# Moving the second half of the output gate from VectorE to GpSimd and spreading the transposes and the output projection over several pipeline steps

A Trainium2 kernel in raw Bass, reviewed for correctness before it was run.

## The reference

~~~python
import numpy as np
import jax
import jax.numpy as jnp
def _softmax(x, axis=-1):
    return jax.nn.softmax(x, axis=axis)
def _gelu(x):
    return jax.nn.gelu(x, approximate=True)
def _silu(x):
    return jax.nn.silu(x)
def _sigmoid(x):
    return jax.nn.sigmoid(x)
def _layernorm(x, axis=-1, eps=1e-05):
    m = jnp.mean(x, axis=axis, keepdims=True)
    v = jnp.var(x, axis=axis, keepdims=True)
    return (x - m) / jnp.sqrt(v + eps)
def _scatter_add(tgt, idx, src, axis=0):
    return tgt.at[idx].add(src)
def _segment_sum(src, seg, n):
    return jax.ops.segment_sum(src, seg, n)
kernel_name = 'mk_seq_postln_d1_jaxref_r8_3d908b'
def setup_inputs(seed: int=0):
    np.random.seed(seed)
    _w = jnp.asarray
    def _L0_attn_setup():
        import jax, jax.numpy as jnp
        import numpy as np
        B, L, D_MODEL = (4, 256, 128)
        D_INNER = 2 * D_MODEL
        D_STATE = 64
        D_CONV = 4
        DT_RANK = D_MODEL // 16
        def _mamba_block(x, ln_w, ln_b, W_in, conv_w, conv_b, W_xproj, W_dt, b_dt, A_log, D, W_out):
            residual = x
            mu = jnp.mean(x, axis=-1, keepdims=True)
            var = jnp.mean(jnp.square(x - mu), axis=-1, keepdims=True)
            xn = (x - mu) * jax.lax.rsqrt(var + 1e-05) * ln_w + ln_b
            xz = xn @ W_in
            xi, z = jnp.split(xz, 2, axis=-1)
            xc = jnp.transpose(xi, (0, 2, 1))
            xc = jax.lax.conv_general_dilated(xc, conv_w, window_strides=(1,), padding=[(D_CONV - 1, 0)], feature_group_count=D_INNER, dimension_numbers=('NCH', 'OIH', 'NCH'))
            xc = jnp.transpose(xc, (0, 2, 1)) + conv_b
            u = jax.nn.silu(xc)
            x_dbl = u @ W_xproj
            dt_r = x_dbl[..., :DT_RANK]
            Bm = x_dbl[..., DT_RANK:DT_RANK + D_STATE]
            Cm = x_dbl[..., DT_RANK + D_STATE:]
            delta = jax.nn.softplus(dt_r @ W_dt + b_dt)
            A = -jnp.exp(A_log)
            def step(h, inputs):
                d_t, B_t, C_t, u_t = inputs
                dA = jnp.exp(d_t[:, :, None] * A)
                h = h * dA + (d_t * u_t)[:, :, None] * B_t[:, None, :]
                y_t = jnp.einsum('bdn,bn->bd', h, C_t)
                return (h, y_t)
            h0 = jnp.zeros((x.shape[0], D_INNER, D_STATE), x.dtype)
            seq = (jnp.transpose(delta, (1, 0, 2)), jnp.transpose(Bm, (1, 0, 2)), jnp.transpose(Cm, (1, 0, 2)), jnp.transpose(u, (1, 0, 2)))
            _, ys = jax.lax.scan(step, h0, seq)
            y = jnp.transpose(ys, (1, 0, 2)) + u * D
            y = y * jax.nn.silu(z)
            out = y @ W_out
            return residual + out
        key = jax.random.key(seed)
        ks = jax.random.split(key, 10)
        inp = {}
        inp['x'] = jax.random.normal(ks[0], (B, L, D_MODEL), dtype=jnp.float32)
        inp['ln_w'] = jnp.ones((D_MODEL,), jnp.float32)
        inp['ln_b'] = jnp.zeros((D_MODEL,), jnp.float32)
        inp['W_in'] = jax.random.normal(ks[1], (D_MODEL, 2 * D_INNER), jnp.float32) / np.sqrt(D_MODEL)
        inp['conv_w'] = jax.random.normal(ks[2], (D_INNER, 1, D_CONV), jnp.float32) / np.sqrt(D_CONV)
        inp['conv_b'] = jax.random.normal(ks[3], (D_INNER,), jnp.float32) * 0.01
        inp['W_xproj'] = jax.random.normal(ks[4], (D_INNER, DT_RANK + 2 * D_STATE), jnp.float32) / np.sqrt(D_INNER)
        inp['W_dt'] = jax.random.normal(ks[5], (DT_RANK, D_INNER), jnp.float32) / np.sqrt(DT_RANK)
        inp['b_dt'] = jax.random.normal(ks[6], (D_INNER,), jnp.float32) * 0.1 - 4.0
        inp['A_log'] = jnp.log(jnp.broadcast_to(jnp.arange(1, D_STATE + 1, dtype=jnp.float32), (D_INNER, D_STATE)))
        inp['D'] = jnp.ones((D_INNER,), jnp.float32)
        inp['W_out'] = jax.random.normal(ks[7], (D_INNER, D_MODEL), jnp.float32) / np.sqrt(D_INNER)
        return inp
    _L0_attn_in = _L0_attn_setup()
    def _L0_ffn_setup():
        import jax, jax.numpy as jnp
        import numpy as np
        L, E, H, F, K = (4, 4, 128, 512, 2)
        B, S = (4, 256)
        EPS = 1e-05
        def _moe_layer(x, rw, rb, g, b, w1, b1, w2, b2):
            logits = jnp.einsum('bsh,he->bse', x, rw) + rb
            probs = jax.nn.softmax(logits, axis=-1)
            vals, idx = jax.lax.top_k(probs, K)
            vals = vals / vals.sum(axis=-1, keepdims=True)
            mu = x.mean(axis=-1, keepdims=True)
            xc = x - mu
            xhat = xc * jax.lax.rsqrt((xc * xc).mean(axis=-1, keepdims=True) + EPS)
            xe = xhat[None] * g[:, None, None, :] + b[:, None, None, :]
            h = jax.nn.gelu(jnp.einsum('ebsh,ehf->ebsf', xe, w1) + b1[:, None, None, :], approximate=False)
            y = jnp.einsum('ebsf,efh->ebsh', h, w2) + b2[:, None, None, :]
            expert_out = x[None] + y
            comb = jnp.einsum('bsk,bske->bse', vals, jax.nn.one_hot(idx, E, dtype=x.dtype))
            return jnp.einsum('bse,ebsh->bsh', comb, expert_out)
        key = jax.random.key(seed)
        ks = jax.random.split(key, 4)
        return {'hidden_states': jax.random.normal(ks[0], (B, S, H), jnp.float32), 'router_w': 0.02 * jax.random.normal(ks[1], (L, H, E), jnp.float32), 'router_b': jnp.zeros((L, E), jnp.float32), 'ln_g': jnp.ones((L, E, H), jnp.float32), 'ln_b': jnp.zeros((L, E, H), jnp.float32), 'w1': 0.02 * jax.random.normal(ks[2], (L, E, H, F), jnp.float32), 'b1': jnp.zeros((L, E, F), jnp.float32), 'w2': 0.02 * jax.random.normal(ks[3], (L, E, F, H), jnp.float32), 'b2': jnp.zeros((L, E, H), jnp.float32)}
    _L0_ffn_in = _L0_ffn_setup()
    _d = {'L0_attn_x': _L0_attn_in['x'], 'L0_attn_ln_w': _L0_attn_in['ln_w'], 'L0_attn_ln_b': _L0_attn_in['ln_b'], 'L0_attn_W_in': _L0_attn_in['W_in'], 'L0_attn_conv_w': _L0_attn_in['conv_w'], 'L0_attn_conv_b': _L0_attn_in['conv_b'], 'L0_attn_W_xproj': _L0_attn_in['W_xproj'], 'L0_attn_W_dt': _L0_attn_in['W_dt'], 'L0_attn_b_dt': _L0_attn_in['b_dt'], 'L0_attn_A_log': _L0_attn_in['A_log'], 'L0_attn_D': _L0_attn_in['D'], 'L0_attn_W_out': _L0_attn_in['W_out'], 'L0_ffn_router_w': _L0_ffn_in['router_w'], 'L0_ffn_router_b': _L0_ffn_in['router_b'], 'L0_ffn_ln_g': _L0_ffn_in['ln_g'], 'L0_ffn_ln_b': _L0_ffn_in['ln_b'], 'L0_ffn_w1': _L0_ffn_in['w1'], 'L0_ffn_b1': _L0_ffn_in['b1'], 'L0_ffn_w2': _L0_ffn_in['w2'], 'L0_ffn_b2': _L0_ffn_in['b2']}
    _x0 = _d['L0_attn_x']
    _d['L0_attn_x'] = jax.random.normal(jax.random.fold_in(jax.random.key(seed), 1), (4, 1024, 128), dtype=_x0.dtype)
    del _x0
    return _d
def reference(L0_attn_x, L0_attn_ln_w, L0_attn_ln_b, L0_attn_W_in, L0_attn_conv_w, L0_attn_conv_b, L0_attn_W_xproj, L0_attn_W_dt, L0_attn_b_dt, L0_attn_A_log, L0_attn_D, L0_attn_W_out, L0_ffn_router_w, L0_ffn_router_b, L0_ffn_ln_g, L0_ffn_ln_b, L0_ffn_w1, L0_ffn_b1, L0_ffn_w2, L0_ffn_b2):
    def _L0_attn_ref(x, ln_w, ln_b, W_in, conv_w, conv_b, W_xproj, W_dt, b_dt, A_log, D, W_out):
        import jax, jax.numpy as jnp
        import numpy as np
        B, L, D_MODEL = (4, 256, 128)
        D_INNER = 2 * D_MODEL
        D_STATE = 64
        D_CONV = 4
        DT_RANK = D_MODEL // 16
        def _mamba_block(x, ln_w, ln_b, W_in, conv_w, conv_b, W_xproj, W_dt, b_dt, A_log, D, W_out):
            residual = x
            mu = jnp.mean(x, axis=-1, keepdims=True)
            var = jnp.mean(jnp.square(x - mu), axis=-1, keepdims=True)
            xn = (x - mu) * jax.lax.rsqrt(var + 1e-05) * ln_w + ln_b
            xz = xn @ W_in
            xi, z = jnp.split(xz, 2, axis=-1)
            xc = jnp.transpose(xi, (0, 2, 1))
            xc = jax.lax.conv_general_dilated(xc, conv_w, window_strides=(1,), padding=[(D_CONV - 1, 0)], feature_group_count=D_INNER, dimension_numbers=('NCH', 'OIH', 'NCH'))
            xc = jnp.transpose(xc, (0, 2, 1)) + conv_b
            u = jax.nn.silu(xc)
            x_dbl = u @ W_xproj
            dt_r = x_dbl[..., :DT_RANK]
            Bm = x_dbl[..., DT_RANK:DT_RANK + D_STATE]
            Cm = x_dbl[..., DT_RANK + D_STATE:]
            delta = jax.nn.softplus(dt_r @ W_dt + b_dt)
            A = -jnp.exp(A_log)
            def step(h, inputs):
                d_t, B_t, C_t, u_t = inputs
                dA = jnp.exp(d_t[:, :, None] * A)
                h = h * dA + (d_t * u_t)[:, :, None] * B_t[:, None, :]
                y_t = jnp.einsum('bdn,bn->bd', h, C_t)
                return (h, y_t)
            h0 = jnp.zeros((x.shape[0], D_INNER, D_STATE), x.dtype)
            seq = (jnp.transpose(delta, (1, 0, 2)), jnp.transpose(Bm, (1, 0, 2)), jnp.transpose(Cm, (1, 0, 2)), jnp.transpose(u, (1, 0, 2)))
            _, ys = jax.lax.scan(step, h0, seq)
            y = jnp.transpose(ys, (1, 0, 2)) + u * D
            y = y * jax.nn.silu(z)
            out = y @ W_out
            return residual + out
        return _mamba_block(x, ln_w, ln_b, W_in, conv_w, conv_b, W_xproj, W_dt, b_dt, A_log, D, W_out)
    def _L0_ffn_ref(hidden_states, router_w, router_b, ln_g, ln_b, w1, b1, w2, b2):
        import jax, jax.numpy as jnp
        import numpy as np
        L, E, H, F, K = (4, 4, 128, 512, 2)
        B, S = (4, 256)
        EPS = 1e-05
        def _moe_layer(x, rw, rb, g, b, w1, b1, w2, b2):
            logits = jnp.einsum('bsh,he->bse', x, rw) + rb
            probs = jax.nn.softmax(logits, axis=-1)
            vals, idx = jax.lax.top_k(probs, K)
            vals = vals / vals.sum(axis=-1, keepdims=True)
            mu = x.mean(axis=-1, keepdims=True)
            xc = x - mu
            xhat = xc * jax.lax.rsqrt((xc * xc).mean(axis=-1, keepdims=True) + EPS)
            xe = xhat[None] * g[:, None, None, :] + b[:, None, None, :]
            h = jax.nn.gelu(jnp.einsum('ebsh,ehf->ebsf', xe, w1) + b1[:, None, None, :], approximate=False)
            y = jnp.einsum('ebsf,efh->ebsh', h, w2) + b2[:, None, None, :]
            expert_out = x[None] + y
            comb = jnp.einsum('bsk,bske->bse', vals, jax.nn.one_hot(idx, E, dtype=x.dtype))
            return jnp.einsum('bse,ebsh->bsh', comb, expert_out)
        x = hidden_states
        for l in range(L):
            x = _moe_layer(x, router_w[l], router_b[l], ln_g[l], ln_b[l], w1[l], b1[l], w2[l], b2[l])
        return x
    x = L0_attn_x
    x = _layernorm(x + _L0_attn_ref(x, L0_attn_ln_w, L0_attn_ln_b, L0_attn_W_in, L0_attn_conv_w, L0_attn_conv_b, L0_attn_W_xproj, L0_attn_W_dt, L0_attn_b_dt, L0_attn_A_log, L0_attn_D, L0_attn_W_out), axis=-1)
    x = _layernorm(x + _L0_ffn_ref(x, L0_ffn_router_w, L0_ffn_router_b, L0_ffn_ln_g, L0_ffn_ln_b, L0_ffn_w1, L0_ffn_b1, L0_ffn_w2, L0_ffn_b2), axis=-1)
    return x
_drawn_inputs = setup_inputs
def setup_inputs(seed=0):
    import zlib
    import numpy as np
    out = dict(_drawn_inputs(seed))
    spreads = {'L0_attn_ln_w': (1.0, 0.2),
     'L0_attn_ln_b': (0.0, 0.1),
     'L0_attn_D': (1.0, 0.2),
     'L0_ffn_router_b': (0.0, 0.1),
     'L0_ffn_ln_g': (1.0, 0.6),
     'L0_ffn_ln_b': (0.0, 0.8),
     'L0_ffn_b1': (0.0, 0.437),
     'L0_ffn_b2': (0.0, 0.1)}
    factors = {'L0_attn_conv_b': 24.064,
     'L0_attn_b_dt': 64.0,
     'L0_attn_W_xproj': 8.0,
     'L0_attn_W_dt': 8.0}
    for name, (base, spread) in spreads.items():
        noise = np.random.default_rng([zlib.crc32(name.encode()), seed]).standard_normal(out[name].shape)
        drawn = base * np.exp(spread * noise) if base else spread * noise
        out[name] = jnp.asarray(drawn.astype(out[name].dtype))
    for name, factor in factors.items():
        out[name] = (out[name] * factor).astype(out[name].dtype)
    return out
~~~

## The kernel before

This version passed the check below.

Parts that the change does not touch are left out, as marked.

~~~python
from contextlib import ExitStack
import numpy as np
import concourse.bass as bass
from concourse import mybir
B, L, H = 4, 1024, 128
DI, N, R, KC = 256, 64, 8, 4
NL, E, F = 4, 4, 512
P = 128
HALVES = DI // P
BP = B // 2
TC = 128
NCH = BP * (L // TC)
DB = 128
NBLK = DI // DB
CB = 512 // TC
QD = 2 * CB
NQ = DB // QD
NP = DB // CB
PARTS = 3
RI = 16
ROWS = PARTS * 2 * RI
NRT = NP // RI
CPT = 4
SEG = TC + 1
TS = TC // 64
NT = NCH * TS
TT = 512
NIT = BP * (L // TT)
EPS = 1e-5
IBLK = 544
GT = 4
NG = NT // GT
SLOTS = NCH // BP + 1
def build(nc, x, vecs, chan, a_log, ident, sel, w_in, w_xproj, w_dt, w_out,
# ... lines 35 to 38 left out
    ALU = mybir.AluOpType
    ACT = mybir.ActivationFunctionType
    AX = mybir.AxisListType
    rows_d = nc.dram_tensor("rows_d", (NIT, 2, DI // 64, ROWS, CB, TT), bf16).ap()
    bc_d = nc.dram_tensor("bc_d", (NIT, 2, P, TT), fp32).ap()
    x1_d = nc.dram_tensor("x1_d", (NCH, P, TS, H), fp32).ap()
    u_d = nc.dram_tensor("u_d", (NIT, 2, DI, TT), fp32).ap()
    sz_d = nc.dram_tensor("sz_d", (NIT, 2, DI, TT), fp32).ap()
    ctx = ExitStack()
    with ctx:
        def sb(name, shape, dt=fp32):
            return ctx.enter_context(nc.sbuf_tensor(name, shape, dt))
        def sem(name):
            return ctx.enter_context(nc.semaphore(name))
        PS = ctx.enter_context(nc.psum_tensor("PS", [P, 8, 512], fp32))
# ... lines 54 to 66 left out
        ARENA = 36200
        arena = sb("arena", [P, ARENA])
        BEHIND = 11100
        with nc.sbuf_tensor("behind", [P, BEHIND], fp32) as behind:
# ... lines 71 to 119 left out
        G = take(HALVES, TS * P)
# ... lines 121 to 144 left out
        X = take(NT, H)
# ... lines 146 to 222 left out
        mult_done = sem("mult_done")
        scan_done = sem("scan_done")
        slot_ready = sem("slot_ready")
        carried = sem("carried")
        y_done = sem("y_done")
        evacuated = sem("evacuated")
        c_spread = sem("c_spread")
        bc_in = sem("bc_in")
        x1_out = sem("x1_out")
        x_in = sem("x_in")
        post_in = sem("post_in")
        post_t = sem("post_t")
        g_link = sem("g_link")
        g_done = sem("g_done")
        out_ready = sem("out_ready")
        p_link = sem("p_link")
        post_done = sem("post_done")
        f_g = sem("f_g")
        f_bp = sem("f_bp")
        f_bias = sem("f_bias")
        f_xhT = sem("f_xhT")
        f_xhTs = sem("f_xhTs")
        f_lg = sem("f_lg")
        f_link = sem("f_link")
        f_rt = sem("f_rt")
# ... lines 248 to 267 left out
        rows_in = [sem(f"rows_in{i}") for i in range(2)]
        f_w = [sem(f"f_w{i}") for i in range(2)]
        f_out = [sem(f"f_out{i}") for i in range(2)]
        CARRY0, Y0, EV0, POST0, FIN0, DU0, X0, LG0, XH0 = NBLK, 2, 2, 1, 1, 1, 16, 1, 1
        A_STORES = 2 * (2 + 1)
        ROW_STORES = 2 * PARTS * 2
        F_LOADS = 16 * (E + 1)
        FS0, FY0 = NG * E, 2 * NG * E
        P_LINKS = 3
        HIDDEN = (0, 1, 6)
        LEAD = 0
        P_SUM, SUM_PARTS, P_EVACUATE = 4, 24, 30
        P_TURN, Q_GATE, P_PROJECT, Q_STATS, P_STORE = 1, 2, 11, 6, 22
        block = ctx.enter_context(nc.Block())
        def run_layers(eng, begin, step):
            def layer(at_layer, following):
                step(at_layer, 0, 0, None, True)
                with eng.Fori(0, NG // 2 - 1) as g2:
                    for gp in range(2):
                        step(at_layer, g2 * 2 + gp + 1, 1 - gp, None, True)
                step(at_layer, NG - 1, 1, following, following is not None)
            begin((0, 0, 0))
            layer((0, 0, 0), (1, 0, 1))
            with eng.Fori(1, NL // 2) as l2:
                layer((l2 * 2 - 1, l2 - 1, 1), (l2 * 2, l2, 0))
# ... lines 293 to 296 left out
        def tokens(v, m, s):
            pair, c = m // (NCH // BP), m % (NCH // BP)
            return v[bass.ds(pair * 2, 2), bass.ds(c * TC + s * 64, 64), :].rearrange("b t h -> t b h")
        def load_bc(eng, m):
            for b in range(2):
                eng.dma_start(bc[N * b:N * b + N, bass.ds(m % 2 * 2 * TC, 2 * TC)].rearrange("n (i t) -> n i t", t=TC),
                              bc_d[m // CPT, b, :, bass.ds(m % CPT * TC, TC)].rearrange("(i n) t -> n i t", n=N)
                              ).then_inc(bc_in, 16)
        def load_rows(eng, m, kk):
            for v in range(2):
                for g in range(NRT):
                    eng.dma_start(rows[0:ROWS, kk, v * NRT + g, :].rearrange("r (j t) -> r j t", t=TC),
                                  rows_d[m // CPT, v, kk * NRT + g, :, :, bass.ds(m % CPT * TC, TC)]
                                  ).then_inc(rows_in[kk], 16)
        def seg(v):
            return v.rearrange("p (c s) -> p c s", s=SEG)
        def run_blocks(eng, emit, tail):
            emit(0, 0, 0, 0)
            for kk in range(1, NBLK):
                emit(0, kk, 1, 0)
            with eng.Fori(1, NCH) as m:
                for kk in range(NBLK):
                    emit(m, kk, 1, int(kk == 1))
            tail(NCH - 1)
        @block.sync
        def _(sp):
            def load_x(pair, half, bb):
                sp.dma_start(xt[:, bb], x[bass.ds(pair * 2 + bb, 1), half * TT:(half + 1) * TT, :]
                             .rearrange("b (s p) h -> p (b s) h", p=P)).then_inc(a_x[bb], 16)
            for bb in range(2):
                load_x(0, 0, bb)
            for dst, src in ((ident_s[:], ident), (sel_t[0:ROWS, :], sel), (vecs_s[:], vecs),
                             (chan_s[:], chan), (A_s[:], a_log),
                             (win_s, w_in), (wx_s, w_xproj.rearrange("(h p) n -> p h n", p=P)),
                             (wdt_s[0:R, :], w_dt), (wout_s[:], w_out.rearrange("(h p) n -> p h n", p=P)),
                             (rb_s[:], router_b), (g_s[:], ln_g), (lb_s[:], ln_b),
                             (b1_s[:], b1)):
                sp.dma_start(dst, src).then_inc(weights, 16)
            with sp.Fori(0, BP) as bp:
                for half in range(2):
# ... lines 337 to 352 left out
                    for bb in range(2):
                        sp.wait_ge(a_p3, 2 * it + bb + 3)
                        apart(sp)
                        for w in range(PARTS):
                            for gl in range(2):
                                r0 = w * 2 * RI + bb * RI
                                sp.dma_start(
                                    rows_d[it].rearrange("v (gh gl) r j t -> gl r j (v gh) t", gl=2)
                                    [gl, r0:r0 + RI].rearrange("i j q t -> (i j) q t"),
                                    part[bb][w][64 * gl:64 * gl + 64].rearrange("p v h t -> p (v h) t")
                                    ).then_inc(a_rows, 16)
            for bb in range(2):
# ... lines 365 to 368 left out
            sp.wait_ge(a_rows, NIT * 16 * ROW_STORES + 16)
            def emit(m, kk, before, post):
                blk = m * NBLK + kk
                if before:
# ... lines 373 to 389 left out
            run_blocks(sp, emit, lambda m: None)
            sp.wait_ge(y_done, NCH * NBLK - 1 + Y0)
            sp.wait_ge(carried, NCH * NBLK - 1 + CARRY0)
            sp.wait_ge(x1_out, 16 * (NCH - 1) + X0)
            chunks = lambda v, lo, hi: v.rearrange("p (m s) h -> p m (s h)", s=TS)[:, lo:hi]
# ... lines 395 to 419 left out
        def _(pool):
            nc.gpsimd.memset(xi[:, :, :, 0:KC - 1], 0.0).then_inc(a_pad, 1)
            nc.gpsimd.memset(carry[:], 0.0).then_inc(zeroed, 1)
            nc.gpsimd.memset(neg_half[:], -0.5).then_inc(zeroed, 1)
            nc.gpsimd.memset(euler[:], float(np.e)).then_inc(zeroed, 1)
            pool.wait_ge(zeroed, 3)
            def rsqrt(rs, asked, answered, count):
                pool.wait_ge(asked, count)
                nc.gpsimd.tensor_tensor(rs, rs, neg_half[:, 0:rs.shape[-1]], ALU.pow).then_inc(answered, 1)
                pool.wait_ge(answered, count)
                apart(pool)
# ... lines 431 to 436 left out
            pool.sem_inc(y_done, Y0)
            pool.sem_inc(evacuated, EV0)
            pool.sem_inc(post_done, POST0)
            pool.sem_inc(du_ready, DU0)
            pool.sem_inc(x1_out, X0)
            pool.sem_inc(post_t, 1)
            pool.sem_inc(f_lg, LG0)
            pool.sem_inc(f_x0, 1)
# ... lines 445 to 453 left out
            for bb in range(2):
                rsqrt(rs_a[:, bb], a_var, a_rs, bb + 1)
            nc.gpsimd.memset(dA, 0.0).then_inc(prepared, 1)
            pool.wait_ge(prepared, 3)
            nc.gpsimd.memset(cd, 0.0).then_inc(zeroed, 1)
            pool.wait_ge(zeroed, 4)
            with pool.Fori(0, BP) as bp:
                for half in range(2):
                    it = bp * 2 + half
                    for bb in range(2):
                        rsqrt(rs_a[:, bb], a_var, a_rs, 2 * it + bb + 3)
                    for bb in range(2):
                        pool.wait_ge(a_p2, 2 * it + bb + 1)
                        nc.gpsimd.tensor_tensor(part[bb][2], rest[:, bb], part[bb][1], ALU.subtract).then_inc(a_p3, 1)
            pool.wait_ge(a_p3, 2 * NIT + 2)
            pool.wait_ge(a_end, 4)
            def emit(m, kk, before, post):
                blk = m * NBLK + kk
                if kk == 1:
                    pool.wait_ge(y_done, blk - 1 + Y0)
                    pool.wait_ge(bc_in, 32 * (m + 1))
                    pool.wait_ge(carried, blk + CARRY0)
                    for b in range(2):
                        dst = cd[64 * b:64 * b + 64].rearrange("p g (i s) -> p g i s", s=34)[:, :, :, b]
                        src = bc[64 * b:64 * b + 64, bass.ds(m % 2 * 2 * TC + TC, TC)].rearrange(
                            "p (g i) -> p g i", i=16)
                        nc.gpsimd.tensor_copy(dst, src).then_inc(c_spread, 1)
                    pool.wait_ge(c_spread, 2 * m + 2)
                pool.wait_ge(carried, blk - NBLK + 1 + CARRY0)
                slot = m % (NCH // BP)
                for q in range(NQ):
                    if before or q > 1:
                        pool.wait_ge(scan_done, blk * NQ + q - 1)
                    nc.gpsimd.tensor_copy(seg(dB[:, q % 2])[:, :, 0],
                                          carry[:, slot, kk * DB + q * QD:kk * DB + (q + 1) * QD]
                                          ).then_inc(slot_ready, 1)
                    if post and q == Q_STATS + 2:
                        rsqrt(rs_m, p_var, p_rs, m)
                pool.wait_ge(scan_done, blk * NQ + NQ)
                nc.gpsimd.tensor_copy(carry[:, slot + 1, kk * DB:(kk + 1) * DB],
                                      seg(hb[:, kk])[:, :, TC]).then_inc(carried, 1)
            def prepare(l, pair, lp):
                pool.wait_ge(f_w[lp], F_LOADS * (pair + 1))
                if not isinstance(l, int) or l > 0:
                    pool.wait_ge(f_wp, E * l)
                for e in range(E):
                    nc.gpsimd.tensor_tensor(w1g[:, e], w1_s[:, lp, e],
                                            g_s[:, bass.ds(l * E + e, 1)].broadcast_to([P, F]), ALU.mult
                                            ).then_inc(f_g, 1)
            def tail(m):
                pool.wait_ge(y_done, NCH * NBLK - 1 + Y0)
                prepare(0, 0, 0)
                rsqrt(rs_m, p_var, p_rs, m + 1)
            run_blocks(pool, emit, tail)
            def stage_exp(n):
                pool.wait_ge(f_lg, n + 1 + LG0)
                nc.gpsimd.tensor_tensor(ex, euler[:].unsqueeze(2).broadcast_to([P, GT, E]), lgt, ALU.pow
                                        ).then_inc(f_rt, 1)
            def stage_scores(n, g, l):
                pool.wait_ge(f_sum, E * n + E)
                pool.wait_ge(f_lm, n + LG0)
                nc.gpsimd.tensor_tensor(scored, X[:, bass.ds(g * GT, GT), :].unsqueeze(2).broadcast_to([P, GT, E, H]),
                                        rw_s[:, bass.ds(l, 1)].broadcast_to([P, GT, E, H]), ALU.mult
                                        ).then_inc(f_scored, 1)
            def stage_bias(n, l, gp):
                pool.wait_ge(f_cw, n + 1)
                pool.wait_ge(f_yb, n + 1)
                nc.gpsimd.tensor_tensor(weighted, b2_s[:, bass.ds(l, 1)].broadcast_to([P, GT, E, H]),
                                        comb[:, gp].rearrange("p (s e) -> p s e", e=E).unsqueeze(3).broadcast_to(
                                            [P, GT, E, H]), ALU.mult).then_inc(f_weighted, 1)
            def begin(first_layer):
                pool.wait_ge(f_last, 1)
# ... lines 526 to 531 left out
            def step(layer, g, gp, new, more):
# ... lines 533 to 538 left out
                if more:
                    stage_exp(n + 1)
                    stage_bias(n + 1, new[0] if new else layer[0], 1 - gp)
                if isinstance(layer[0], int) and layer[0] == NL - 1 and not (isinstance(g, int) and g == 0):
                    rsqrt(rs_o, o_var, o_rs, g)
            run_layers(pool, begin, step)
            rsqrt(rs_o, o_var, o_rs, NG)
        @block.scalar
        def _(act):
            act.wait_ge(weights, 16 * 13)
            nc.scalar.activation(A_s[:], A_s[:], ACT.Exp).then_inc(a_start, 1)
            with act.Fori(0, BP) as bp:
                for half in range(2):
# ... lines 552 to 587 left out
                    for bb in range(2):
                        act.wait_ge(a_du, 2 * it + bb + 1)
                        nc.scalar.activation(part[bb][0], dd[:, bb], ACT.Identity).then_inc(a_p1, 1)
                    for bb in range(2):
                        act.wait_ge(a_rest, 2 * it + bb + 1)
                        nc.scalar.activation(part[bb][1], rest[:, bb], ACT.Identity).then_inc(a_p2, 1)
            load_bc(act, 0)
            load_rows(act, 0, 0)
# ... lines 596 to 598 left out
            def evacuate(m, kk):
                act.wait_ge(y_done, m * NBLK + kk + 1 + Y0)
                if kk == 0:
                    act.wait_ge(post_t, m + 1)
                nc.scalar.activation(ysb[:, :, kk * DB:(kk + 1) * DB],
                                     PS[:, 4 + kk, 0:TS * DB].rearrange("p (s d) -> p s d", d=DB),
                                     ACT.Identity).then_inc(evacuated, 1)
            def store_x1(m):
                act.wait_ge(post_done, m + 1 + POST0)
                act.dma_start(x1_d[m], x1c).then_inc(x1_out, 16)
            def emit(m, kk, before, post):
                blk = m * NBLK + kk
                for p in range(NP):
# ... lines 612 to 626 left out
            def tail(m):
                evacuate(m, NBLK - 1)
                act.wait_ge(carried, NCH * NBLK + CARRY0)
                act.dma_start(b2_s, b2.rearrange("p (l e h) -> p l e h", l=NL, e=E)).then_inc(b2_in, 16)
                store_x1(m)
# ... lines 632 to 646 left out
        def _(pe):
            pe.wait_ge(weights, 16 * 13)
            with pe.Fori(0, BP) as bp:
                for half in range(2):
                    it = bp * 2 + half
                    pe.wait_ge(a_rl, 2 * it + 2)
                    for bb in range(2):
                        pe.wait_ge(a_xn, 2 * it + bb + 1)
                        for s in range(4):
                            last = nc.tensor.transpose(PS[:, 4 * bb + 3, s * P:(s + 1) * P], xn[:, bb, s], ident_s[:])
                        last.then_inc(a_tp, 1)
                    for bb in range(2):
                        pe.wait_ge(a_xnT, 2 * it + bb + 1)
                        for c in range(2):
                            last = nc.tensor.matmul(PS[:, 4 * bb + c, :], win_s[:, c * P:(c + 1) * P], xnT[:, bb],
                                                    start=True, stop=True)
                        last.then_inc(a_xip, 1)
                    for bb in range(2):
                        for c in range(2, 4):
                            last = nc.tensor.matmul(PS[:, 4 * bb + c, :], win_s[:, c * P:(c + 1) * P], xnT[:, bb],
                                                    start=True, stop=True)
                        last.then_inc(a_zp, 1)
                    for bb in range(2):
                        pe.wait_ge(a_u, 2 * it + bb + 1)
                        for h in range(HALVES):
                            last = nc.tensor.matmul(PS[0:R, 4 * bb, :], wx_s[:, h, 0:R], u_s[:, bb, h],
                                                    start=(h == 0), stop=(h == 1))
                        last.then_inc(a_dtp, 1)
                        for h in range(HALVES):
                            last = nc.tensor.matmul(PS[:, 4 * bb + 1, :], wx_s[:, h, R:], u_s[:, bb, h],
                                                    start=(h == 0), stop=(h == 1))
                        last.then_inc(a_xp, 1)
                    for bb in range(2):
                        pe.wait_ge(a_dtr, 2 * it + bb + 1)
                        pe.wait_ge(a_sz, 2 * it + bb + 1)
                        for h in range(HALVES):
                            last = nc.tensor.matmul(PS[:, 4 * bb + 2 + h, :], wdt_s[0:R, h * P:(h + 1) * P],
                                                    dtr_s[0:R, bb, :], start=True, stop=True)
                        last.then_inc(a_v, 1)
            pe.wait_ge(a_v, 8)
            pe.sem_inc(a_end, 1)
            def sum_states(m, kk, part):
                if part == 0:
                    blk = m * NBLK + kk
                    pe.wait_ge(scan_done, (blk + 1) * NQ)
                    pe.wait_ge(evacuated, blk - 1 + EV0)
                    if kk == 0:
                        pe.wait_ge(c_spread, 2 * m + 2)
                for step in range(part * TC // SUM_PARTS, (part + 1) * TC // SUM_PARTS):
                    s, i, j = step // 64, step % 64 // 4, step % 4
                    t = s * 64 + j * 16 + i
                    last = nc.tensor.matmul(PS[32 * j:32 * j + 32, 4 + kk, s * DB:(s + 1) * DB],
                                            cd[:, s * 4 + j, 32 * i:32 * i + 32], seg(hb[:, kk])[:, :, 1 + t],
                                            start=(i == 0), stop=(i == 15), tile_position=(0, 32 * j))
                if part == SUM_PARTS - 1:
                    last.then_inc(y_done, 1)
            def turn(m):
                pe.wait_ge(evacuated, (m + 1) * NBLK + EV0)
                for h in range(HALVES):
                    for s in range(TS):
                        last = nc.tensor.transpose(PS[:, 6, (h * TS + s) * P:(h * TS + s + 1) * P],
                                                   ysb[:, s, h * P:(h + 1) * P], ident_s[:])
                last.then_inc(post_t, 1)
            def project(m):
                pe.wait_ge(g_done, m + 1)
                for s in range(TS):
                    for h in range(HALVES):
                        last = nc.tensor.matmul(PS[:, 7, s * P:(s + 1) * P], G[:, h, s * P:(s + 1) * P],
                                                wout_s[:, h], start=(h == 0), stop=(h == 1))
                last.then_inc(out_ready, 1)
            def spread_delta(blk, kk, p, reused):
                if reused:
                    pe.wait_ge(exp_done, blk * NP + p - 1)
                i, g = p % RI, p // RI
                nc.tensor.matmul(PS[:, p % 2, :], selb[:, i * P:(i + 1) * P], rows[0:ROWS, kk, g, :],
                                 start=True, stop=True).then_inc(arg_ready, 1)
            def spread_du(blk, kk, p, reused):
                if reused:
                    pe.wait_ge(mult_done, blk * NP + p - 1)
                i, g = p % RI, p // RI
                nc.tensor.matmul(PS[:, 2 + p % 2, :], selb[:, i * P:(i + 1) * P], rows[0:ROWS, kk, NRT + g, :],
                                 start=True, stop=True).then_inc(du_ready, 1)
            def emit(m, kk, before, post):
                blk = m * NBLK + kk
                pe.wait_ge(rows_in[kk], 64 * m + 64)
                for p in range(NP):
                    spread_delta(blk, kk, p, before or p > 1)
                    if p >= LEAD:
                        spread_du(blk, kk, p - LEAD, before or p - LEAD > 1)
                    elif before:
                        spread_du(blk - 1, 1 - kk, NP + p - LEAD, 1)
                    if post and p == P_TURN:
                        turn(m - 1)
                    if post and p == P_PROJECT:
                        project(m - 1)
                    if before and 0 <= p - P_SUM < SUM_PARTS:
                        sum_states(m if kk else m - 1, 1 - kk, p - P_SUM)
            def tail(m):
                for p in range(NP - LEAD, NP):
                    spread_du(m * NBLK + NBLK - 1, NBLK - 1, p, 1)
                for part in range(SUM_PARTS):
                    sum_states(m, NBLK - 1, part)
                turn(m)
                project(m)
            run_blocks(pe, emit, tail)
            def stage_xh(n):
                pe.wait_ge(f_xn, n + 1)
                for s in range(GT):
                    last = nc.tensor.transpose(PS[:, 5, s * P:(s + 1) * P], xhs[:, s], ident_s[:])
                last.then_inc(f_xhT, 1)
            def bias_of_offset(l, pair, lp):
                pe.wait_ge(f_w[lp], F_LOADS * (pair + 1))
                for ec in range(E * GT):
                    e, c = ec // GT, ec % GT
                    last = nc.tensor.matmul(PS[:, 4, ec:ec + 1], w1_s[:, lp, e, c * P:(c + 1) * P],
                                            lb_s[:, bass.ds(l * E + e, 1)], start=True, stop=True)
                last.then_inc(f_bp, 1)
                pe.wait_ge(f_bias, l + 1)
            def first(n, lp, gp, e):
                for c in range(GT):
                    i = E * GT * n + GT * e + c
                    pe.wait_ge(f_gelu, i + (3 if e == c == 0 else 1))
                    for part_w, part_x in ((0, 0), (0, 1), (1, 0)):
                        last = nc.tensor.matmul(PS[:, HIDDEN[(GT * e + c) % 3], :],
                                                w1p[:, lp, part_w, e, c * P:(c + 1) * P],
                                                xhT[:, gp, part_x],
                                                start=(part_w + part_x == 0), stop=(part_w == 1))
                    last.then_inc(f_h, 1)
            def second(n, lp, e):
                pe.wait_ge(f_gelu, E * GT * n + GT * e + GT + 3)
                pe.wait_ge(f_sum, FS0 + E * n + e - 1)
                for s in range(GT):
                    for c in range(GT):
                        last = nc.tensor.matmul(PS[:, 2 + e % 2, s * P:(s + 1) * P], hT[:, e % 2, c, s * P:(s + 1) * P],
                                                w2_s[:, lp, e * GT + c], start=(c == 0), stop=(c == GT - 1))
                last.then_inc(f_y, 1)
            def begin(first_layer):
                bias_of_offset(*first_layer)
                stage_xh(0)
                pe.wait_ge(f_xhTs, 1)
            def step(layer, g, gp, new, more):
                l, pair, lp = layer
                n = l * NG + g
                if isinstance(g, int) and g == 0:
                    pe.wait_ge(f_wp, l * E + E)
                pe.wait_ge(f_xhTs, n + 1)
                first(n, lp, gp, 0)
                if new:
# ... lines 795 to 806 left out
        def _(dve):
# ... lines 808 to 839 left out
            dve.wait_ge(a_start, 1)
            nc.vector.tensor_scalar(A_s[:], A_s[:], -1.0, None, ALU.mult).then_inc(prepared, 1)
            nc.vector.tensor_copy(selb[:], sel_t[0:ROWS, :]).then_inc(prepared, 1)
            dve.wait_ge(a_pad, 1)
            with dve.Fori(0, BP) as bp:
                for half in range(2):
                    it = bp * 2 + half
                    for bb in range(2):
                        dve.wait_ge(a_xi, 2 * it + bb + 1)
                        for t in range(KC):
                            for h in range(HALVES):
# ... lines 851 to 854 left out
                                else:
                                    last = nc.vector.scalar_tensor_tensor(conv[:, bb, h], xi[:, bb, h, t:t + TT], tap,
                                                                          conv[:, bb, h], ALU.mult, ALU.add)
                            if t < KC - 1:
                                last.then_inc(a_tap, 1)
# ... lines 860 to 872 left out
                    for bb in range(2):
                        dve.wait_ge(a_mag, 4 * it + 1 + bb)
                        for h in range(HALVES):
                            last = nc.vector.tensor_scalar(rl[:, bb, h], PS[:, 4 * bb + 2 + h, :],
                                                           chan_s[:, h, KC + 1:KC + 2], 0.0, ALU.add, ALU.max)
# ... lines 878 to 892 left out
                        nc.vector.tensor_tensor(dd[:, bb, 0], lg[:, bb], rl[:, bb], ALU.add).then_inc(a_delta, 1)
                    for bb in range(2):
                        dve.wait_ge(a_delta, 2 * it + bb + 1)
                        nc.vector.tensor_tensor(dd[:, bb, 1], dd[:, bb, 0], u_s[:, bb], ALU.mult).then_inc(a_du, 1)
                    for bb in range(2):
                        dve.wait_ge(a_p1, 2 * it + bb + 1)
                        nc.vector.tensor_tensor(rest[:, bb], dd[:, bb], part[bb][0], ALU.subtract).then_inc(a_rest, 1)
            dve.wait_ge(a_du, 2 * NIT)
            dve.sem_inc(a_end, 1)
            dve.wait_ge(a_xn, 2 * NIT + 2)
            dve.wait_ge(a_p3, 2 * NIT + 2)
            dve.wait_ge(a_end, 4)
            def gate(m):
                dve.wait_ge(post_in, 96 * m + 96)
                dve.wait_ge(post_t, m + 2)
                tok = lambda v: v.rearrange("p b (s t) -> p s t b", s=TS)
                flat = lambda v: v.rearrange("p (s t b) -> p s t b", s=TS, b=2)
                for h in range(HALVES):
                    last = nc.vector.scalar_tensor_tensor(flat(G[:, h]), tok(usz[:, 0, h]),
                                                          chan_s[:, h, KC + 2:KC + 3],
                                                          flat(PS[:, 6, h * TS * P:(h + 1) * TS * P]),
                                                          ALU.mult, ALU.add)
                last.then_inc(g_link, 1)
                dve.wait_ge(g_link, m + 1)
                for h in range(HALVES):
                    last = nc.vector.tensor_tensor(flat(G[:, h]), flat(G[:, h]), tok(usz[:, 1, h]), ALU.mult)
                last.then_inc(g_done, 1)
            def chunk_stats(m):
                dve.wait_ge(out_ready, m + 1)
                nc.vector.scalar_tensor_tensor(xsum, xres, 2.0,
                                               PS[:, 7, 0:TS * H].rearrange("p (s h) -> p s h", h=H),
                                               ALU.mult, ALU.add).then_inc(p_link, 1)
                dve.wait_ge(p_link, m * P_LINKS + 1)
                moments(p_link, m * P_LINKS + 1, lambda s: xsum[:, s], st_m, mv_m, rs_m, TS, p_var)
            def chunk_norm(m):
                dve.wait_ge(x1_out, 16 * m + X0)
                dve.wait_ge(p_rs, m + 1)
                scaled(lambda s: xsum[:, s], mv_m, rs_m, lambda s: x1c[:, s], TS).then_inc(post_done, 1)
            def emit(m, kk, before, post):
                blk = m * NBLK + kk
                dve.wait_ge(bc_in, 32 * (m + 1))
                Bc = bc[:, bass.ds(m % 2 * 2 * TC, TC)].unsqueeze(1).broadcast_to([P, CB, TC])
                def times_b(q, r):
# ... lines 936 to 938 left out
                    nc.vector.tensor_tensor(seg(dB[:, q % 2])[:, r * CB:(r + 1) * CB, 1:],
                                            PS[:, 2 + r, :].rearrange("p (c t) -> p c t", c=CB), Bc,
                                            ALU.mult).then_inc(mult_done, 1)
                times_b(0, 0)
                for q in range(NQ):
                    times_b(q, 1)
                    if q < NQ - 1:
                        times_b(q + 1, 0)
                    dve.wait_ge(mult_done, blk * NP + 2 * q + 2)
                    dve.wait_ge(exp_done, blk * NP + 2 * q + 2)
                    dve.wait_ge(slot_ready, blk * NQ + q + 1)
                    if q == 0 and kk == 1 and isinstance(m, int):
                        dve.wait_ge(a_rows, NIT * 16 * ROW_STORES + 16)
                    if q == 0:
                        dve.wait_ge(y_done, blk - 1 + Y0)
                        dve.wait_ge(carried, blk - 1 + CARRY0)
                    nc.vector.tensor_tensor_scan(hb[:, kk, q * QD * SEG:(q + 1) * QD * SEG], dA[:, q % 2],
                                                 dB[:, q % 2], 0.0, ALU.mult, ALU.add).then_inc(scan_done, 1)
                    if post and q == Q_GATE:
                        gate(m - 1)
                    if post and q == Q_STATS:
                        chunk_stats(m - 1)
                    if post and q == Q_STATS + 1:
                        chunk_norm(m - 1)
            def split_w1(l, lp):
                for e in range(E):
                    dve.wait_ge(f_g, E * l + e + 1)
                    nc.vector.tensor_copy(w1p[:, lp, 0, e], w1g[:, e]).then_inc(f_upper, 1)
                for e in range(E):
                    dve.wait_ge(f_upper, E * l + e + 1)
                    nc.vector.tensor_tensor(w1p[:, lp, 1, e], w1g[:, e], w1p[:, lp, 0, e].bitcast(fp32), ALU.subtract
                                            ).then_inc(f_wp, 1)
            def tail(m):
                dve.wait_ge(scan_done, NCH * NBLK * NQ)
                split_w1(0, 0)
                gate(m)
                chunk_stats(m)
                chunk_norm(m)
            run_blocks(dve, emit, tail)
            dve.wait_ge(carried, NCH * NBLK + CARRY0)
            dve.wait_ge(post_done, NCH + POST0)
            dve.wait_ge(f_w[0], F_LOADS)
            nc.vector.memset(order, 0.0).then_inc(f_sum, FS0)
            dve.wait_ge(f_sum, FS0)
            dve.wait_ge(x_in, 16)
            nc.vector.tensor_copy(X[:, NT - TS:], x1c).then_inc(f_last, 1)
            dve.wait_ge(f_last, 1)
            F_LINKS = 12
            def at(v, g, s):
                return v[:, bass.ds(g * GT + s, 1), :].rearrange("p a h -> p (a h)")
            def stage_norm(n, g):
                dve.wait_ge(f_sum, E * n + E)
                dve.wait_ge(f_xhT, n + XH0)
                normalise(f_link, n * F_LINKS, lambda s: at(X, g, s), st_f, mv_f, rs_f, lambda s: xhs[:, s], GT,
                          f_var, f_rs, n + 1).then_inc(f_xn, 1)
            def each(v):
                return v.unsqueeze(2).broadcast_to([P, GT, E])
            def stage_scores(n, l):
                dve.wait_ge(f_scored, n + 1)
# ... lines 998 to 1006 left out
            def stage_router(n, gp):
# ... lines 1008 to 1011 left out
                dve.wait_ge(f_link, n * F_LINKS + 6)
                nc.vector.tensor_tensor(pr, ex, each(sm), ALU.mult).then_inc(f_link, 1)
                dve.wait_ge(f_link, n * F_LINKS + 7)
                for j in range(E):
# ... lines 1016 to 1025 left out
                dve.wait_ge(f_link, n * F_LINKS + 9)
                nc.vector.scalar_tensor_tensor(selp, rank, 2.0, pr, ALU.is_lt, ALU.mult).then_inc(f_link, 1)
                dve.wait_ge(f_link, n * F_LINKS + 10)
                nc.vector.reduce_sum(sm, selp, AX.X).then_inc(f_link, 1)
# ... lines 1030 to 1032 left out
                cw = comb[:, gp].rearrange("p (s e) -> p s e", e=E)
                nc.vector.tensor_tensor(cw, selp, each(sm), ALU.mult).then_inc(f_cw, 1)
                dve.wait_ge(f_cw, n + 1)
                nc.vector.reduce_sum(csum[:, gp], cw, AX.X).then_inc(f_cs, 1)
# ... lines 1037 to 1065 left out
            O_LINKS = 3
# ... lines 1067 to 1111 left out
_INS = ["x", "vecs", "chan", "a_log", "ident", "sel", "w_in", "w_xproj", "w_dt", "w_out",
        "router_w", "router_b", "ln_g", "ln_b", "w1", "b1", "w2", "b2"]
def kernel(L0_attn_x, L0_attn_ln_w, L0_attn_ln_b, L0_attn_W_in, L0_attn_conv_w, L0_attn_conv_b, L0_attn_W_xproj,
# ... lines 1115 to 1144 left out
    for name in _INS:
        a = np.ascontiguousarray(data[name])
        arrays[f"in_{name}"] = a
        args.append(nc.dram_tensor(f"in_{name}", a.shape, mybir.dt.from_np(a.dtype), kind="ExternalInput").ap())
    out = nc.dram_tensor("out_dram", (B, L, H), mybir.dt.float32, kind="ExternalOutput").ap()
# ... lines 1150 to 1153 left out
~~~

## The change

The gate product `G * silu(z)` moves from VectorE, which is busy with the scan, to GpSimd. VectorE keeps only the part that reads PSUM, `y + u * D`, now called `skip`. On TensorE the four transposes of `turn` and the two column groups of `project` are issued one per pair step instead of in a burst, so the matmuls that feed the scan are delayed less. The step constants (`P_TURN`, `P_PROJECT`, `Q_STATS`, `P_STORE`) are shifted to match the longer chain.

~~~diff
--- before.py
+++ after.py
@@ -231,9 +231,9 @@
         x1_out = sem("x1_out")
         x_in = sem("x_in")
         post_in = sem("post_in")
         post_t = sem("post_t")
-        g_link = sem("g_link")
+        skipped = sem("skipped")
         g_done = sem("g_done")
         out_ready = sem("out_ready")
         p_link = sem("p_link")
         post_done = sem("post_done")
@@ -276,9 +276,9 @@
         P_LINKS = 3
         HIDDEN = (0, 1, 6)
         LEAD = 0
         P_SUM, SUM_PARTS, P_EVACUATE = 4, 24, 30
-        P_TURN, Q_GATE, P_PROJECT, Q_STATS, P_STORE = 1, 2, 11, 6, 22
+        P_TURN, Q_GATE, P_PROJECT, Q_STATS, P_STORE = 0, 2, 12, 7, 24
         block = ctx.enter_context(nc.Block())
         def run_layers(eng, begin, step):
             def layer(at_layer, following):
                 step(at_layer, 0, 0, None, True)
@@ -307,8 +307,12 @@
                 for g in range(NRT):
                     eng.dma_start(rows[0:ROWS, kk, v * NRT + g, :].rearrange("r (j t) -> r j t", t=TC),
                                   rows_d[m // CPT, v, kk * NRT + g, :, :, bass.ds(m % CPT * TC, TC)]
                                   ).then_inc(rows_in[kk], 16)
+        def by_token(v):
+            return v.rearrange("p b (s t) -> p s t b", s=TS)
+        def by_step(v):
+            return v.rearrange("p (s t b) -> p s t b", s=TS, b=2)
         def seg(v):
             return v.rearrange("p (c s) -> p c s", s=SEG)
         def run_blocks(eng, emit, tail):
             emit(0, 0, 0, 0)
@@ -466,8 +470,14 @@
                         pool.wait_ge(a_p2, 2 * it + bb + 1)
                         nc.gpsimd.tensor_tensor(part[bb][2], rest[:, bb], part[bb][1], ALU.subtract).then_inc(a_p3, 1)
             pool.wait_ge(a_p3, 2 * NIT + 2)
             pool.wait_ge(a_end, 4)
+            def gate(m):
+                pool.wait_ge(skipped, m + 1)
+                for h in range(HALVES):
+                    last = nc.gpsimd.tensor_tensor(by_step(G[:, h]), by_step(G[:, h]), by_token(usz[:, 1, h]),
+                                                   ALU.mult)
+                last.then_inc(g_done, 1)
             def emit(m, kk, before, post):
                 blk = m * NBLK + kk
                 if kk == 1:
                     pool.wait_ge(y_done, blk - 1 + Y0)
@@ -486,8 +496,10 @@
                         pool.wait_ge(scan_done, blk * NQ + q - 1)
                     nc.gpsimd.tensor_copy(seg(dB[:, q % 2])[:, :, 0],
                                           carry[:, slot, kk * DB + q * QD:kk * DB + (q + 1) * QD]
                                           ).then_inc(slot_ready, 1)
+                    if post and q == Q_GATE + 1:
+                        gate(m - 1)
                     if post and q == Q_STATS + 2:
                         rsqrt(rs_m, p_var, p_rs, m)
                 pool.wait_ge(scan_done, blk * NQ + NQ)
                 nc.gpsimd.tensor_copy(carry[:, slot + 1, kk * DB:(kk + 1) * DB],
@@ -502,8 +514,9 @@
                                             ).then_inc(f_g, 1)
             def tail(m):
                 pool.wait_ge(y_done, NCH * NBLK - 1 + Y0)
                 prepare(0, 0, 0)
+                gate(m)
                 rsqrt(rs_m, p_var, p_rs, m + 1)
             run_blocks(pool, emit, tail)
             def stage_exp(n):
                 pool.wait_ge(f_lg, n + 1 + LG0)
@@ -699,22 +712,23 @@
                                             cd[:, s * 4 + j, 32 * i:32 * i + 32], seg(hb[:, kk])[:, :, 1 + t],
                                             start=(i == 0), stop=(i == 15), tile_position=(0, 32 * j))
                 if part == SUM_PARTS - 1:
                     last.then_inc(y_done, 1)
-            def turn(m):
-                pe.wait_ge(evacuated, (m + 1) * NBLK + EV0)
+            def turn(m, part):
+                if part == 0:
+                    pe.wait_ge(evacuated, (m + 1) * NBLK + EV0)
+                h, s = part // TS, part % TS
+                last = nc.tensor.transpose(PS[:, 6, part * P:(part + 1) * P], ysb[:, s, h * P:(h + 1) * P],
+                                           ident_s[:])
+                if part == HALVES * TS - 1:
+                    last.then_inc(post_t, 1)
+            def project(m, s):
+                pe.wait_ge(g_done, m + 1)
                 for h in range(HALVES):
-                    for s in range(TS):
-                        last = nc.tensor.transpose(PS[:, 6, (h * TS + s) * P:(h * TS + s + 1) * P],
-                                                   ysb[:, s, h * P:(h + 1) * P], ident_s[:])
-                last.then_inc(post_t, 1)
-            def project(m):
-                pe.wait_ge(g_done, m + 1)
-                for s in range(TS):
-                    for h in range(HALVES):
-                        last = nc.tensor.matmul(PS[:, 7, s * P:(s + 1) * P], G[:, h, s * P:(s + 1) * P],
-                                                wout_s[:, h], start=(h == 0), stop=(h == 1))
-                last.then_inc(out_ready, 1)
+                    last = nc.tensor.matmul(PS[:, 7, s * P:(s + 1) * P], G[:, h, s * P:(s + 1) * P],
+                                            wout_s[:, h], start=(h == 0), stop=(h == 1))
+                if s == TS - 1:
+                    last.then_inc(out_ready, 1)
             def spread_delta(blk, kk, p, reused):
                 if reused:
                     pe.wait_ge(exp_done, blk * NP + p - 1)
                 i, g = p % RI, p // RI
@@ -734,21 +748,23 @@
                     if p >= LEAD:
                         spread_du(blk, kk, p - LEAD, before or p - LEAD > 1)
                     elif before:
                         spread_du(blk - 1, 1 - kk, NP + p - LEAD, 1)
-                    if post and p == P_TURN:
-                        turn(m - 1)
-                    if post and p == P_PROJECT:
-                        project(m - 1)
+                    if post and 0 <= p - P_TURN < HALVES * TS:
+                        turn(m - 1, p - P_TURN)
+                    if post and 0 <= p - P_PROJECT < TS:
+                        project(m - 1, p - P_PROJECT)
                     if before and 0 <= p - P_SUM < SUM_PARTS:
                         sum_states(m if kk else m - 1, 1 - kk, p - P_SUM)
             def tail(m):
                 for p in range(NP - LEAD, NP):
                     spread_du(m * NBLK + NBLK - 1, NBLK - 1, p, 1)
                 for part in range(SUM_PARTS):
                     sum_states(m, NBLK - 1, part)
-                turn(m)
-                project(m)
+                for part in range(HALVES * TS):
+                    turn(m, part)
+                for s in range(TS):
+                    project(m, s)
             run_blocks(pe, emit, tail)
             def stage_xh(n):
                 pe.wait_ge(f_xn, n + 1)
                 for s in range(GT):
@@ -901,23 +917,17 @@
             dve.sem_inc(a_end, 1)
             dve.wait_ge(a_xn, 2 * NIT + 2)
             dve.wait_ge(a_p3, 2 * NIT + 2)
             dve.wait_ge(a_end, 4)
-            def gate(m):
+            def skip(m):
                 dve.wait_ge(post_in, 96 * m + 96)
                 dve.wait_ge(post_t, m + 2)
-                tok = lambda v: v.rearrange("p b (s t) -> p s t b", s=TS)
-                flat = lambda v: v.rearrange("p (s t b) -> p s t b", s=TS, b=2)
                 for h in range(HALVES):
-                    last = nc.vector.scalar_tensor_tensor(flat(G[:, h]), tok(usz[:, 0, h]),
+                    last = nc.vector.scalar_tensor_tensor(by_step(G[:, h]), by_token(usz[:, 0, h]),
                                                           chan_s[:, h, KC + 2:KC + 3],
-                                                          flat(PS[:, 6, h * TS * P:(h + 1) * TS * P]),
+                                                          by_step(PS[:, 6, h * TS * P:(h + 1) * TS * P]),
                                                           ALU.mult, ALU.add)
-                last.then_inc(g_link, 1)
-                dve.wait_ge(g_link, m + 1)
-                for h in range(HALVES):
-                    last = nc.vector.tensor_tensor(flat(G[:, h]), flat(G[:, h]), tok(usz[:, 1, h]), ALU.mult)
-                last.then_inc(g_done, 1)
+                last.then_inc(skipped, 1)
             def chunk_stats(m):
                 dve.wait_ge(out_ready, m + 1)
                 nc.vector.scalar_tensor_tensor(xsum, xres, 2.0,
                                                PS[:, 7, 0:TS * H].rearrange("p (s h) -> p s h", h=H),
@@ -954,9 +964,9 @@
                         dve.wait_ge(carried, blk - 1 + CARRY0)
                     nc.vector.tensor_tensor_scan(hb[:, kk, q * QD * SEG:(q + 1) * QD * SEG], dA[:, q % 2],
                                                  dB[:, q % 2], 0.0, ALU.mult, ALU.add).then_inc(scan_done, 1)
                     if post and q == Q_GATE:
-                        gate(m - 1)
+                        skip(m - 1)
                     if post and q == Q_STATS:
                         chunk_stats(m - 1)
                     if post and q == Q_STATS + 1:
                         chunk_norm(m - 1)
@@ -970,9 +980,9 @@
                                             ).then_inc(f_wp, 1)
             def tail(m):
                 dve.wait_ge(scan_done, NCH * NBLK * NQ)
                 split_w1(0, 0)
-                gate(m)
+                skip(m)
                 chunk_stats(m)
                 chunk_norm(m)
             run_blocks(dve, emit, tail)
             dve.wait_ge(carried, NCH * NBLK + CARRY0)
~~~

## The check

The check is the build for the chip, then a run in the instruction-level simulator with its race detector on. The run must end, and the outputs must be finite and agree with the reference within bounds. The ways it can end:

A. it passes
B. a data race: two accesses to the same memory (SBUF, PSUM or DRAM) that nothing orders, a PSUM bank conflict among them
C. a semaphore race: a wait that different increments can meet, or an increment or clear that is not ordered with a wait and can change what the wait sees
D. deadlock or hang: instructions wait on each other for ever, whether the build finds the cycle, the simulator stops, or the run times out
E. NaN or inf turns up in an output or on the way
F. wrong values: finite, but they differ from the reference by more than the check allows
G. a read of memory that was never written or still holds another tile's data, or an access out of bounds
H. the build refuses the kernel: no space, an operand or instruction that the hardware rules do not allow, or a check of the builder such as low-precision accumulation
I. the chip stops the program with an error

## The review, before the run

The riskiest point is the new three-engine chain for `G`, so that comes first.

**G.** VectorE writes it in `skip` and signals on the second half with `last.then_inc(skipped, 1)`. GpSimd waits `pool.wait_ge(skipped, m + 1)`, multiplies in place with the same access pattern for input and output, and signals `g_done`. TensorE waits `pe.wait_ge(g_done, m + 1)` in both `project` parts. For the next chunk, `skip(m)` overwrites `G` only after `chunk_stats(m-1)` waited for `out_ready`. That signal comes from the last matmul of `project(m-1, 1)`, so the old reads and GpSimd's old write are both behind it.

**usz.** GpSimd does not wait on `post_in` itself, but VectorE did before `skipped`, so the order carries over. The reload on the SP queue is in lines not shown. `post_done`, or any VectorE signal after `chunk_stats`, follows `out_ready`, hence `g_done`, hence GpSimd's read. A reload gated by `g_done` is also right.

**PSUM bank 6.** `turn` writes columns `part * P`, with `h, s = part // TS, part % TS`, the same layout as before. `post_t` rises only on part 3. VectorE's read of chunk m-1 precedes `turn(m)` through `skipped`, `g_done` and the wait in `project(m-1)`. GpSimd never touches PSUM.

**PSUM bank 7.** Each `s` is a closed group of two matmuls. The `start` of `s=1` clears written-bits, not the finished data of `s=0`. The matmuls placed between them go to other banks. `project(m)` follows `chunk_stats(m-1)` through VectorE order and `skipped`.

**ysb.** `evacuate(m, 0)` waits `post_t >= m+1`, which is 1 initial plus m turns. This still covers all four transposes.

**Counts.** `skipped` and `g_done` rise once per chunk: 15 in the loop, one in `tail`. Waits go from 1 to 16. Repeating the `g_done` wait in `project(m, 1)` is harmless, because the next increment needs `out_ready` of this chunk.

**Deadlock, block (m,1).**
- TensorE stops at p=0 for `evacuated >= 2m+2`. That belongs to the previous block, whose spreads are all issued and whose sums end at p=27.
- VectorE runs `skip` after scan 2, which needs pairs up to p=6. The turns end at p=3.
- GpSimd enters `gate` after the slot for q=3. Scan 2 needs slots 0 to 2 only, so `skipped` can arrive. Slot 4 follows.
- TensorE waits for `g_done` at p=12, by when scan 3 has finished. If it stalls there, nothing in the gate chain needs p=13.
- `chunk_stats` after scan 7 needs `out_ready` from p=13.
- GpSimd's `rsqrt` at q=9 needs `p_var` from after scan 7, and its slot copy needs scans 0 to 7. `chunk_norm` after scan 8 then gets `p_rs`.
- The store at p=24 belongs to q=12, after that. `P_STORE` moved by as much as the statistics did.

**Tail.** GpSimd runs `prepare`, `gate(15)`, `rsqrt`. VectorE runs `split_w1` (fed by `prepare`), `skip(15)`, statistics. TensorE runs sums, turns, projection. The orders agree and no cycle forms. The first later FFN user of bank 6 is on TensorE, which already waited for `g_done`.

**Shapes and rules.** `by_step` and `by_token` both give `[P, 2, 64, 2]`, the same views as the removed lambdas. Other GpSimd `tensor_tensor` calls already take three free dimensions. The arithmetic is the same product in fp32. `g_link` has no remaining use in the shown code, and the semaphore count is unchanged.

**Least trusted place.** In GpSimd's `gate`, only the second of two `tensor_tensor` instructions increments `g_done`, while TensorE reads both halves of `G`. Every other shown GpSimd instruction carries its own increment. The GPSIMD page of the Trainium skill warns that consecutive Pool instructions are not a barrier between cores. However, each core takes its instructions in order, and an instruction completes only when all eight cores have finished. The second completion therefore implies the first for a reader on another engine, and the two halves do not depend on each other.

Chances: A 0.87, B 0.05, C 0.01, D 0.02, E 0.005, F 0.01, G 0.01, H 0.02, I 0.005.

Forecast: A

## The result

The version passed the check.

## Why

The pass agrees with the lines shown. No earlier failing try of this change is printed, so the slips below are worked out from the code and not run.

**G over three engines.** VectorE writes both halves in `skip` and ends with `last.then_inc(skipped, 1)`. GpSimd waits `pool.wait_ge(skipped, m + 1)`, multiplies in place and raises `g_done`. TensorE waits `pe.wait_ge(g_done, m + 1)`. The next `skip` follows `chunk_stats`, which waited for `out_ready`, so the old `G` has been read by then. Had `project` waited on `skipped`, it would have raced with GpSimd's multiply.

**One increment for two multiplies.** Only the second GpSimd multiply raises `g_done`, while TensorE reads both halves of `G`. The race detector was on and reported nothing. The halves are disjoint, so nothing has to hold between the two multiplies themselves.

**Counts.** NCH is 16. The loop `eng.Fori(1, NCH)` gives 15 gates, for chunks 0 to 14, and `tail` gives the one for chunk 15. `skipped` and `g_done` therefore run from 1 to 16, against waits of `m + 1`. TensorE waits on `g_done` twice per chunk, but the next increment needs `out_ready`, which is raised only in the second part.

**Waits inside a block.** `skip` comes after scan 2. Before that scan VectorE runs `times_b(3, 0)`, which needs the pair p=6. TensorE first stops for `g_done` at p=12, so that pair has been issued. With `P_PROJECT` at 5 it would have stopped before issuing p=6, and the block would have deadlocked.

GpSimd enters `gate` after the slot copy for q=3, and scan 2 needs only slots 0 to 2. A gate after the copy for q=1 would have held back slot 2, on which scan 2 and then `skipped` depend.

**Order in the tail.** On GpSimd `prepare(0, 0, 0)` stands before `gate(m)`. On VectorE `split_w1(0, 0)`, which waits for `f_g` from `prepare`, stands before `skip(m)`. With the two GpSimd calls exchanged, GpSimd would wait for `skipped` while VectorE waited for `f_g`, for ever.

**PSUM.** The four parts of `turn` cover the same columns as before, with `h, s = part // TS, part % TS`. Within `turn`, `post_t` rises only at `part == HALVES * TS - 1`. `project(m, s)` closes the accumulation group of one column range before the next opens. Splitting by `h` instead would leave both groups open in bank 7. The PSUM page of the Trainium skill says a start clears written-bits over the whole bank in the quadrants written, so the first group's second product would overwrite its first.

**usz.** VectorE waits `post_in` before `skipped`, so GpSimd sees loaded data. The reload, and the queue that issues it, are in lines left out. They are unchanged and cannot use `g_link`, which no longer exists, but which semaphore they use is not shown.

The evidence does not settle whether the new placement is faster, nor by which rule the race detector orders the first GpSimd multiply before TensorE's reads.

## On a chip

The simulator pass leaves open whether one completion count on the second GpSimd multiply also covers the first on silicon. The GPSIMD page of the Trainium skill makes it likely, since an instruction completes only when all eight cores are done and a core starts the next instruction after finishing its share of the last; this is an inference, and no chip run is shown.

## The review in hindsight

The forecast was right. What decided it was the walk through block (m,1) with numbers: `skip` needs pairs up to p=6, TensorE stops for `g_done` only at p=12, and GpSimd enters `gate` after the slot for q=3. Together with the tail orders this closed the deadlock question.

The place named as least trusted, one increment for two GpSimd multiplies, was argued from in-order issue and the completion of all eight cores, and the detector raised no objection.

One point could have been tighter. For the reload of `usz` the review listed the semaphores that would be safe. The removal of `g_link` also shows that the unchanged lines left out cannot depend on it, since a remaining use would have failed when the kernel was built.

## What to carry to other kernels

When a step of an in-place chain moves to another engine, replace the same-engine link with a semaphore in each direction: from writer to new writer to reader, and from reader back to the first writer. Then take each new blocking wait and find the last pair, slot or load that its signaller needs. If the waiting engine issues that item itself, it must come before the wait in that engine's own order; if another engine issues it, check that this engine is not held up by the same chain. Do this in the loop and separately in the tail. When a burst of matmuls is split over steps, cut it so that each accumulation group is closed before another one starts in the same PSUM bank and quadrants.
